# A change to a kernel

A Trainium2 kernel in Tile. Each change is traced through the code before it is run; then its result is given, and at the end why.

## The kernel

This version passes the check below. Parts that the changes do not touch are left out, as marked.

~~~python
from contextlib import ExitStack
from collections import deque
import numpy as np
import concourse.bass as bass
import concourse.tile as tile
from concourse import mybir
F32 = mybir.dt.float32
F32R = mybir.dt.float32r
BF16 = mybir.dt.bfloat16
AF = mybir.ActivationFunctionType
ALU = mybir.AluOpType
AX = mybir.AxisListType
PSUM = bass.MemoryType.PSUM
DRAM = bass.MemoryType.DRAM
P = 128
D = 256
H = 16
C = 16
E = 8
HID = 128
QC = 512
TQ = QC // P
VW = 4 * (C + 1) + 15
# ... lines 24 to 38 stand in the diff
        nonlocal at
        a = np.broadcast_to(np.asarray(a, np.float32), (P, np.shape(a)[-1]))
        cols[name] = (at, at + a.shape[1])
        parts.append(a)
        at += a.shape[1]
    i = np.arange(P)
    put("ident", np.eye(P))
    put("ones", np.ones((P, P)))
    e = np.arange(E)
# ... lines 48 to 53 stand in the diff
def pad_array(L):
    pad = np.zeros((32, L), np.float32)
    pad[15] = 1.0
    return pad
def body(tc, B, L, cols, x, wqkv, bqk, wst, bst, bv, wo, bo, wg, w1, w2, w3, sw1, sw2, sw3, ebias, cst, pad, out):
    nc = tc.nc
    V, S, G, T = nc.vector, nc.scalar, nc.gpsimd, nc.tensor
    nchunk = B * L // QC
    NT = B * L // P
    NK = L // P
    NKC = L // QC
    NPER = L // QC
    MXS = 2 * 4 * 2 * NKC // NK
    ctx = ExitStack()
    pool = lambda name, bufs=1, space=None: ctx.enter_context(
        tc.tile_pool(name=name, bufs=bufs, **({"space": space} if space else {})))
    cp = pool("const")
    sb = pool("sb")
# ... lines 72 to 75 left out
    def mtile(name):
        return ps_m.tile([P, 512], F32, tag="m", name=name)
    NOSYNC = mybir.DependencyInfo(mybir.DependencyClass.NoSync, mybir.DependencyReason.DATA)
    chain = [None]
    def core(ins):
        if chain[0] is not None:
            tc.add_manual_dep(ins.ins, chain[0], NOSYNC, reason="order")
        chain[0] = ins.ins.name
    def rows(t, c):
        return t[c * QC:(c + 1) * QC, :].rearrange("(t p) d -> p t d", p=P)
    def xtile(name):
        return sb.tile([P, TQ, D], F32, tag="x", name=name, bufs=3)
    def f4(name, dt=F32):
        return sb.tile([P, 2, QC], dt, tag="f4", name=name, bufs=3)
    def hl(name, tag="hl", bufs=4):
        return [sb.tile([P, 2, QC], F32R, tag=tag, name=f"{name}{q}", bufs=bufs) for q in "hl"]
    xin = {}
    def load_x(ch, **kw):
        xin[ch] = sb.tile([P, TQ, D], F32, name=f"x_{ch}", **(kw or dict(tag="x", bufs=3)))
        nc.sync.dma_start(xin[ch], rows(x, ch))
    load_x(0)
    cs = cp.tile([P, cst.shape[1]], F32, tag="cs", name="cs")
    K = {n: cs[:, a:b] for n, (a, b) in cols.items()}
    ident = K["ident"]
# ... lines 100 to 103 left out
    def split(name, tmp, out=None):
        h, l = out or [cp.tile([P, 2, tmp.shape[2]], F32R, tag=f"{name}{q}", name=f"{name}{q}") for q in "hl"]
        S.copy(h, tmp)
        V.tensor_tensor(l, tmp, h.bitcast(F32), ALU.subtract)
        return h, l
# ... lines 109 to 117 left out
    t_v = load_w(wqkv[:, 512:768], "vst", 2)
    load_x(2)
    b_qk = small("b_qk", bqk, [P, 4])
    b_o = small("b_o", bo.partition_broadcast(P), [P, D])
    bvc = small("bvc", bv, [P, 2])
    wob = sb.tile([P, 2, QC], F32, tag="et", name="wob", bufs=6)
# ... lines 124 to 132 left out
    kst = [cp.tile([P, 2, L], F32R, tag=f"kst{i}", name=f"kst{i}") for i in range(2)]
    qst = [cp.tile([P, 2, QC], F32R, tag=f"qst{i}", name=f"qst{i}") for i in range(3)]
    kd = [dr.tile([H, 64, L], F32, tag=f"kd{i}", name=f"kd{i}") for i in range(2)]
    qd = [dr.tile([H, 64, L], F32, tag=f"qd{i}", name=f"qd{i}") for i in range(2)]
# ... lines 137 to 141 left out
    def fill_rows(t, r0, h0, h1, tok=slice(0, L)):
        src = pad[r0:r0 + 16, tok]
        nc.sync.dma_start(t[h0:h1, 48:64, tok], src.unsqueeze(0).broadcast_to([h1 - h0, 16, src.shape[1]]))
    def layernorm(X, Y, name):
        st = sb.tile([P, TQ, 6], F32, tag="bnst", name=f"st_{name}", bufs=2)
# ... lines 147 to 152 left out
        V.tensor_scalar(rs[:, 0, :], mv[:, :, 1], EPS, None, ALU.add)
        G.tensor_tensor(rs[:, 0, :], rs[:, 0, :], nhalf, ALU.pow)
        yield
        V.scalar_tensor_tensor(rs[:, 1, :], mv[:, :, 0], -1.0, rs[:, 0, :], ALU.mult, ALU.mult)
        yield
        for i in range(TQ):
# ... lines 159 to 176 stand in the diff
                G.tensor_tensor(l[:, c, :], f[:, c, :], h[:, c, :].bitcast(F32), ALU.subtract)
            yield
        return h, l
    mark = {}
    def wait(n):
# ... lines 182 to 188 stand in the diff
        tok = slice(c * QC, (c + 1) * QC)
        pp = (alloc or mtile)(f"pp_{n}")
# ... lines 191 to 206 stand in the diff
            nc.sync.dma_start(dst[h0:h0 + 8, 16 * r:16 * r + 16, tok], src.bitcast(F32))
# ... lines 208 to 215 stand in the diff
            mm3(pv[:, j * D:(j + 1) * D], xT, w_v, slice(i * P, (i + 1) * P), slice(0, D))
        if alloc:
            yield
        for j in range(2):
            S.copy(vt[:, :, j, 0:68].rearrange("p g (h c) -> p g h c", c=17)[:, :, :, 0:16],
                   pv[:, j * D:(j + 1) * D].rearrange("p (g h c) -> p g h c", g=4, c=16))
        k0 = c * TQ + 2 * half
        nc.sync.dma_start(vd[b % 2][:, :, k0:k0 + 2, :], vt)
    xls = {}
    def norm(b, c):
# ... lines 226 to 233 stand in the diff
        for i in range(TQ):
            G.tensor_tensor(X[:, i, :], X[:, i, :], xl[:, i, :], ALU.add)
            if i % 2:
                yield
        for i in range(TQ):
            G.tensor_tensor(X[:, i, :], X[:, i, :], b_o, ALU.add)
            if i % 2:
                yield
# ... lines 242 to 250 stand in the diff
            yield
        for half in range(2):
            yield from v_proj(b, c, half)
            yield
        yield from residual(b, c)
        del xTs[b, c]
    oh = cp.tile([P, NT, 2, E], BF16, tag="oh", name="oh")
    wgt = cp.tile([P, NT, 2], F32, tag="wgt", name="wgt")
    def route(ch, x2T):
# ... lines 260 to 286 left out
        s4 = sel.rearrange("p t (g k) -> p t g k", k=2)
# ... lines 288 to 322 left out
    abT = cp.tile([P, E, 8], F32, tag="abT", name="abT")
    acc8 = cp.tile([8, D], F32, tag="acc8", name="acc8")
    x8 = cp.tile([P, 2, 8], F32, tag="x8", name="x8")
    def tables():
# ... lines 327 to 337 left out
        for e in range(E):
            if e + 1 < E:
                load(e + 1)
            yield from wait(3)
            pa = mtile(f"ta{e}")
# ... lines 343 to 349 left out
        G.tensor_tensor(abT, bT, aT[:, 0], ALU.mult)
        yield from wait(2)
        pt = mtile("tb")
        T.transpose(pt[:, 0:P], aT.rearrange("p d e j -> p (d e j)"), ident)
        for d in range(2):
            r0 = 64 * d
# ... lines 356 to 402 stand in the diff
            pt = mtile(f"mo_{g}")
# ... lines 404 to 410 stand in the diff
            pu = ps_st.tile([P, 2, QC], F32, tag="st", name=f"mu_{g}")
            for q in range(4):
                for h, a in enumerate((ah, al)):
                    T.matmul(pu[:, q // 2, (q % 2) * 256:(q % 2 + 1) * 256], oT[:, q, :], r2(a), start=h == 0, stop=h == 1)
            th = ths[g] = sb.tile([P, GR, HID], F32, tag="et", name=f"mth_{g}", bufs=6)
            r0 = g * GR
            for q in range(4):
                S.activation(th[:, q, :], pu[:, 0, q * HID:(q + 1) * HID], AF.Sigmoid, scale=wf[:, r0 + q:r0 + q + 1])
            V.tensor_tensor(th[:, 4:8, :], pu[:, 1, :].rearrange("p (q h) -> p q h", q=4),
                            wf[:, r0 + 4:r0 + 8].unsqueeze(2).broadcast_to([P, 4, HID]), ALU.mult)
            S.activation(r2(th[:, 4:8, :]), r2(th[:, 4:8, :]), AF.Sigmoid)
# ... lines 422 to 444 stand in the diff
        n = f"{b}_{c}"
        w = H * QC // P
        s1 = sb.tile([P, w], F32, tag="s1", name=f"s1_{n}", bufs=1)[0:nh * QC // w, :]
        tok = slice(c * QC, (c + 1) * QC)
        nc.sync.dma_start(s1, ad[b % 2][0:nh, 16, tok].rearrange("h (a n) -> h a n", n=w))
        parts = [(t, min(P, 16 * nh - P * t)) for t in range(2) if 16 * nh > P * t]
        for t, np_ in parts:
            nc.sync.dma_start(aT[0:np_, t, :], ad[b % 2][8 * t:8 * t + np_ // 16, 0:16, tok])
        yield from wait(1 + lag)
# ... lines 454 to 456 left out
        rb = f4(f"rb_{n}")
        for t, np_ in parts:
            nc.sync.dma_start(rb[0:np_, t, :], rd[8 * t * QC:(8 * t + np_ // 16) * QC].rearrange("(h q) -> h q", q=QC)
                              .unsqueeze(1).broadcast_to([np_ // 16, 16, QC]))
        yield from wait(3 + lag)
        for t, np_ in parts:
# ... lines 463 to 469 stand in the diff
        R = xtile(f"res_{n}")
        nc.sync.dma_start(R, rows(resd, ch))
        if not fast:
            ahl = hl(f"at_{n}")
            yield from heads_in(b, c, H, f4(f"aT_{n}"), ahl, G, 3 if b == B - 1 else 0)
            yield from wait(2)
        x1 = sb.tile([P, TQ, D], F32, tag="x1", name=f"x1_{n}", bufs=2)
        for half in range(2):
            po = mtile(f"po_{n}_{half}")
            for j in range(2):
                i = 2 * half + j
                mm3(po[:, j * D:(j + 1) * D], ahl, W["w_o"], slice(i * P, (i + 1) * P), slice(0, D))
            V.tensor_tensor(r2(x1[:, 2 * half:2 * half + 2, :]), po, r2(R[:, 2 * half:2 * half + 2, :]), ALU.add)
            yield
# ... lines 484 to 490 stand in the diff
        n = f"{b}_{c}l"
        last["ahl"] = hl(f"at_{n}")
        yield from heads_in(b, c, H - 4, f4(f"aT_{n}"), last["ahl"], G, 3)
    def last_heads(ao):
        pt = mtile("lh0")
        for i in range(TQ):
# ... lines 497 to 499 left out
        at = sb.tile([P, TQ, P], F32, tag="qkf", name="lh_at", bufs=2)
        G.memset(at, 0.0)
        V.reciprocal(rc, p4[:, :, :, 16])
        V.tensor_tensor(at[:, :, 64:].rearrange("p t (h c) -> p t h c", c=16), p4[:, :, :, 0:16],
                        rc.unsqueeze(3).broadcast_to([P, TQ, 4, 16]), ALU.mult)
        pt = mtile("lh1")
        for i in range(TQ):
            T.transpose(pt[:, i * P:(i + 1) * P], at[:, i, :], ident)
# ... lines 508 to 516 stand in the diff
            th = sb.tile([P, QC], F32, tag="sth", name=f"th_{n}_{m}", bufs=2)
# ... lines 518 to 532 stand in the diff
        yield
        for half in range(2):
            pd = mtile(f"pd_{n}_{half}")
            for j in range(2):
                i = 2 * half + j
                mm3(pd[:, j * D:(j + 1) * D], hhl, W["s_2"], slice(i * P, (i + 1) * P), slice(0, D))
            xv = r2(x1[:, 2 * half:2 * half + 2, :])
            V.tensor_tensor(xv, pd, xv, ALU.add)
            yield
        if ch == 0:
            S.copy(acc8, x1[0:8, 0, :])
            nc.sync.dma_start(out[8:P, :], x1[8:P, 0, :])
# ... lines 545 to 562 stand in the diff
        if ch == 0:
# ... lines 564 to 589 stand in the diff
    units = [(b, g, c) for b in range(B - 1) for g in range(4) for c in range(NPER)]
    units += [(B - 1, g, c) for h in range(2) for g in range(4) for c in range(h * NPER // 2, (h + 1) * NPER // 2)]
    fresh = [u == 0 or units[u][:2] != units[u - 1][:2] for u in range(len(units))]
    kset = np.cumsum(fresh) - 1
    vst = {}
# ... lines 595 to 598 left out
        for t, src, new in ((qst[u % 3], qd[b % 2][4 * g:4 * g + 4, :, c * QC:(c + 1) * QC], True),
                            (kst[int(kset[u] % 2)], kd[b % 2][4 * g:4 * g + 4], fresh[u])):
            if new:
                nc.sync.dma_start(t.bitcast(F32), src.rearrange("(p h) r n -> (h r) p n", p=2))
    def load_v(u):
        b, g, c = units[u]
        if fresh[u]:
            vst[kset[u]] = sb.tile([P, NK, VW], F32, tag="vst", name=f"vst_{kset[u]}", bufs=2)
            mark["D"] = nc.sync.dma_start(vst[kset[u]], vd[b % 2][:, g]).ins
    later = deque()
    qz = []
    def mx_stream():
        for u in range(len(units)):
            ms = sb.tile([P, 4, TQ, NKC], F32, tag="ms", name=f"ms_{u}", bufs=2)
            for kc in range(NKC):
                for p in range(2):
                    kt_, qt_ = kq(u, p)
                    for qt in range(TQ):
                        for j in range(2):
                            pm = mtile(f"mx_{u}_{kc}{p}{qt}{j}")
                            r0 = 64 * j
                            keys = slice(kc * QC, (kc + 1) * QC)
                            if u == 0 and kc:
                                T.matmul(pm, qz[p][:, j, qt * P:(qt + 1) * P], kt_[:, keys], start=True, stop=True)
# ... lines 623 to 629 stand in the diff
    def finish_mx(u, ms):
        mm = sb.tile([P, 4 * TQ], F32, tag="mm", name=f"mm_{u}", bufs=2)
        V.tensor_reduce(mm, ms.rearrange("p h q k -> p (h q) k"), AX.X, ALU.max)
        def tr():
            pt = mtile(f"mt_{u}")
            ins = T.transpose(pt[0:4 * TQ, 0:P], mm, ident).ins
            mr = sb.tile([4 * TQ, P], F32R, tag="mr", name=f"mr_{u}", bufs=2)
# ... lines 637 to 655 stand in the diff
    ps_p4 = ps_p.__enter__()
    def alloc(name):
        return ps_p4.tile([P, 512], F32, tag="p", name=name)
    def run(gen):
        for _ in gen:
            pass
    def stack(c, q, p, dst):
        n = f"{q}{c}{p}"
        ps = alloc(f"sk_{n}")
# ... lines 665 to 671 stand in the diff
        V.scalar_tensor_tensor(dst, hi.bitcast(F32), b_st[:, 4 + q:5 + q], f, ALU.mult, ALU.add)
    def key_stack(c, p):
        return stack(c, 0, p, kst[0][:, p, c * QC:(c + 1) * QC])
    def parts_of(name, tmp):
        t = sb.tile([P, 2, 2, D], F32R, tag="et", name=name, bufs=6)
        return split(name, tmp, (t[:, 0], t[:, 1]))
    def turn_half(c, half):
# ... lines 679 to 681 left out
        pt = alloc(f"pt_x0_{c}{half}")
        for i in range(TQ):
            T.transpose(pt[:, i * P:(i + 1) * P], xls[0, c][:, i, half * P:(half + 1) * P], ident)
        yield
        S.copy(h, pt)
# ... lines 687 to 693 stand in the diff
        pb0 = alloc("bo")
        for t in range(2):
            T.matmul(pb0[:, :D], wob[:, t, D:D + P], wob[:, t, 0:D], start=t == 0, stop=t == 1)
        yield
        V.tensor_tensor(b_o, pb0[:, :D], b_o, ALU.add)
# ... lines 699 to 705 left out
        for _ in range(n):
# ... lines 707 to 713 left out
        for gen, at in jobs:
            run(gen)
    def period(c, *more):
        jobs = []
        if c == 0:
            jobs += [(x, (2, 2)) for x in (sk[1], sq[1])] + [(spread_q(), (11, 12, 13, 14))]
        if c + 1 < NPER:
# ... lines 721 to 732 stand in the diff
    ordered = tc.manual_schedule(engines={ENG.Activation})
    ordered.__enter__()
    with tc.manual_schedule(engines={ENG.PE, ENG.DVE, ENG.Pool}):
        for i in range(2):
            qz.append(sb.tile([P, 2, QC], F32R, tag="et", name=f"qz{i}", bufs=6))
            G.memset(r2(qz[i]).bitcast(F32), 0.0)
        res = [residual(0, c) for c in range(4)]
        ln = [norm(0, c) for c in range(3)]
        th = [turn_half(0, h) for h in range(2)]
# ... lines 742 to 747 stand in the diff
        for _ in range(2):
            steps(th[0])
            steps(th[1])
# ... lines 751 to 756 stand in the diff
        steps(ln[1])
        steps(sk[0])
        steps(sq[0])
        steps(sq[1])
        steps(sq[0])
        run(ln[1])
# ... lines 763 to 771 stand in the diff
        period(1, (qp(1, 0), (3, 6)), (ln[3], range(1, 11)), (res[2], (5, 6)), (res[1], range(8, 16)))
        fill_rows(qd[0], 16, 0, 4)
        load_unit(1)
        period(2, (qp(0, 0), (3, 6)), (qp(0, 2), (14, 15)), (res[3], (5, 6)), (res[2], range(8, 16)))
        period(3, (qp(1, 2), (4, 6)), (qp(2, 0), (7, 9)), (qp(2, 2), (10, 12)), (res[3], range(7, 16)))
# ... lines 777 to 779 left out
        for k in range(LEAD0 * MXS):
            next(mxs, None)
            if k in (1, 5):
                next(p30, None)
            if k in (7, 11):
                next(p32, None)
        run(p30)
        run(p32)
# ... lines 788 to 818 stand in the diff
    ready = []
    av = None
    def do_av():
        nonlocal av
        while ready:
            u, kt, es = ready.pop(0)
# ... lines 825 to 827 left out
            for q in range(4):
                core(T.matmul(av[32 * q:32 * q + 32, :], vst[kset[u]][:, kt, 17 * q:17 * q + 32], es[q // 2][:, q % 2, :],
                              start=kt == 0, stop=kt == NK - 1, tile_position=(0, 32 * q)))
            if kt == NK - 1:
                finish_unit(u, av)
                if b == B - 1 and g == 3 and u < len(units) - 1:
                    queue.append(post(b, c))
# ... lines 835 to 861 stand in the diff
                    st = ps_st.tile([P, 2, QC], F32, tag="st", name=f"st_{u}_{kt}_{p}")
                    for j in range(2):
# ... lines 864 to 873 stand in the diff
                elif op == "L":
                    for _ in range(len(later)):
                        left, run = later.popleft()
                        if left <= 0:
                            run()
# ... lines 879 to 895 stand in the diff
            if kt == NK // 2 and u + 1 < len(units):
                load_v(u + 1)
    drain()
# ... lines 899 to 908 stand in the diff
    for q, b0 in enumerate((256, 0)):
        t[q, :, :, 0:3] = b[b0:b0 + 64].reshape(2, 2, 1, 16)
    t[0, :, :, 3, 15] = 1.0
    r = np.arange(P) % 64 // 16
    return np.concatenate([t.reshape(4, P).T] + [-(r == k)[:, None].astype(np.float32) for k in (2, 1)], 1)
# ... lines 914 to 942 left out
def kernel(**inputs):
# ... lines 944 to 946 left out
    B, L, _ = inputs["L0_attn_x"].shape
# ... lines 948 to 952 left out
        body(tc, B, L, cols, out=out, **args)
    r = run_bass_kernel_spmd(nc, [a], core_ids=[0])
    return r.results[0]["out"].reshape(B, L, D)
~~~

## The check

Each version is built for the chip and then run in the instruction-level simulator with its race detector on. The run must end, and the outputs must be finite and agree with the reference within bounds. A version can fail by a data race, a semaphore race, a deadlock, NaN or inf, wrong values, a read of memory that it has not written, or a refusal by the build. The simulator fills memory that was never written with NaN and refuses most reads of bytes that still belong to an earlier tile. Tile gives a tile its slot at its first write; tiles of one tag take their slots in the order in which the code first writes them, while other ready work may be reordered; a deadlock over slots is found when the kernel is built. The race detector takes semaphore waits and drains, with what follows from them, as order. Queue order serves between TensorE's matmuls and transposes, except in the row-tile case below; on another engine it does not order a compute instruction's write after an earlier compute instruction's read, whatever the distance. It also counts as data races, when nothing orders them, two engines on one PSUM bank and 32-partition quadrant, reads included; two matmuls from different row tiles of one tiling mode into one bank and quadrant; and two Pool instructions in which different Q7 cores both read or both write the same 16 partitions, the cores being counted from each operand's start partition. A wait on an engine's compute instruction covers its earlier compute instructions. Most reads of SBUF or PSUM bytes last written under another tensor's name are refused, padding included.

## Change 1, to the kernel above

~~~diff
--- before.py
+++ after.py
@@ -24,15 +24,11 @@
 EPS = 1e-5
 SCALE = 1.0 / 16.0
 BIG = 3e38
+LEAD = 4
+LEAD0 = 3
 PACE = 0.5
-CHAIN = 1
-LWAIT = 1
-LEADN = 4
-LEAD0 = 3
-LOADK = 4
-MRQ = 0
-ORDU = 4
-PAT = ("S M1 X S M1 A M1 L X M1",)
+PACE_LAST = 0.6
+OPS = "S M X S M A M L X M".split()
 def const_array(rows):
     cols, at, parts = {}, 0, []
     def put(name, a):
@@ -48,6 +44,9 @@
     put("tri8", (e[None, :] < e[:, None]).astype(np.float32).reshape(1, -1))
     g = np.arange(4)
     put("tri4", (g[None, :] < g[:, None]).astype(np.float32).reshape(1, -1))
+    put("below", (i[:, None] < np.arange(E + 1)[None, :]).astype(np.float32))
+    put("pair", (i[:, None] % 64 == np.arange(64)[None, :]).astype(np.float32))
+    put("eight", (i[:, None] % 32 == np.arange(8)[None, :]).astype(np.float32))
     nt = rows // P
     put("rows", (2 * (np.arange(nt)[None, :, None] * P + i[:, None, None]) + np.arange(2)[None, None, :]).reshape(P, -1))
     return np.ascontiguousarray(np.concatenate(parts, 1)), cols
@@ -159,18 +158,17 @@
             S.activation(Y[:, i, :], X[:, i, :], AF.Identity, scale=rs[:, 0, i:i + 1], bias=rs[:, 1, i:i + 1])
             if i % 2:
                 yield
-    def to_channels(src, name, keep=None, alloc=None, fast=False, space=()):
-        f = keep if keep is not None or fast else f4(f"f_{name}")
-        h, l = hl(f"t_{name}", *space)
+    def to_channels(src, name, keep=None, fast=False, out=None):
+        f = keep if keep is not None else f4(f"f_{name}")
+        h, l = out or hl(f"t_{name}")
         for c in range(2):
-            pt = (alloc or mtile)(f"pt_{name}{c}")
+            pt = mtile(f"pt_{name}{c}")
             for i in range(TQ):
                 T.transpose(pt[:, i * P:(i + 1) * P], src[:, i, c * P:(c + 1) * P], ident)
             if fast:
+                S.copy(f[:, c, :], pt)
                 S.copy(h[:, c, :], pt)
                 V.tensor_tensor(l[:, c, :], pt, h[:, c, :].bitcast(F32), ALU.subtract)
-                if keep is not None:
-                    S.copy(f[:, c, :], pt)
             else:
                 S.copy(f[:, c, :], pt)
                 S.copy(h[:, c, :], f[:, c, :])
@@ -182,7 +180,10 @@
         for _ in range(n):
             yield
     xTs = {}
-    def qk_proj(b, c, m, alloc=None, fast=False):
+    vts = [cp.tile([P, 4, 2, VW], F32, tag=f"vt{i}", name=f"vt{i}") for i in range(2)]
+    for t in vts:
+        G.memset(t, 1.0)
+    def qk_proj(b, c, m, alloc=None):
         n = f"{b}_{c}_{m}"
         xT = xTs[b, c]
         w = w_k if m >= 2 else w_q
@@ -191,16 +192,12 @@
         mm3(pp, w, xT, slice((m % 2) * P, (m % 2 + 1) * P), slice(0, QC))
         if alloc:
             yield
-        hi = sb.tile([P, QC], F32R, tag="hi", name=f"hi_{n}", bufs=2)
-        lo = sb.tile([P, QC], F32R, tag="lo", name=f"lo_{n}", bufs=2)
-        if fast:
-            S.activation(hi, pp, AF.Identity, bias=b_qk[:, m:m + 1])
-            V.scalar_tensor_tensor(lo, pp, b_qk[:, m:m + 1], hi.bitcast(F32), ALU.add, ALU.subtract)
-        else:
-            f = sb.tile([P, QC], F32, tag="qkf", name=f"qkf_{n}", bufs=2)
-            S.activation(f, pp, AF.Identity, bias=b_qk[:, m:m + 1])
-            S.copy(hi, f)
-            mark["G"] = G.tensor_tensor(lo, f, hi.bitcast(F32), ALU.subtract).ins
+        hi = sb.tile([P, QC], F32R, tag="hi", name=f"hi_{n}", bufs=3)
+        lo = sb.tile([P, QC], F32R, tag="lo", name=f"lo_{n}", bufs=3)
+        f = sb.tile([P, QC], F32, tag="qkf", name=f"qkf_{n}", bufs=2)
+        S.activation(f, pp, AF.Identity, bias=b_qk[:, m:m + 1])
+        S.copy(hi, f)
+        mark["G"] = G.tensor_tensor(lo, f, hi.bitcast(F32), ALU.subtract).ins
         h0 = 8 * (m % 2)
         dst = (kd if m >= 2 else qd)[b % 2]
         for r, src in enumerate((hi, hi, lo) if m >= 2 else (hi, lo, hi)):
@@ -208,8 +205,7 @@
     def v_proj(b, c, half, alloc=None):
         n = f"{b}_{c}_{half}"
         xT = xTs[b, c]
-        vt = sb.tile([P, 4, 2, VW], F32, tag="vt", name=f"vt_{n}", bufs=2)
-        G.memset(vt, 1.0)
+        vt = vts[half]
         pv = (alloc or mtile)(f"pv_{n}")
         for j in range(2):
             i = 2 * half + j
@@ -226,8 +222,6 @@
         n = f"{b}_{c}"
         xls[b, c] = sb.tile([P, TQ, D], F32, tag="xn", name=f"xl_{n}", bufs=2)
         yield from layernorm(xin[b * NPER + c], xls[b, c], f"a{n}")
-    def turn(b, c, alloc=None, fast=False, space=()):
-        xTs[b, c] = yield from to_channels(xls[b, c], f"x{b}_{c}", alloc=alloc, fast=fast, space=space)
     def residual(b, c):
         ch = b * NPER + c
         X, xl = xin.pop(ch), xls.pop((b, c))
@@ -242,9 +236,9 @@
         nc.sync.dma_start(rows(resd, ch), X)
     def qkv(b, c):
         load_x(b * NPER + c)
-        yield
+        yield from wait(4)
         yield from norm(b, c)
-        yield from turn(b, c)
+        xTs[b, c] = yield from to_channels(xls[b, c], f"x{b}_{c}")
         yield
         for m in (2, 3, 0, 1):
             yield from qk_proj(b, c, m)
@@ -356,47 +350,51 @@
             S.copy(ah[r0:r0 + 64, d, :], pt[r0:r0 + 64, 0:P])
             V.tensor_tensor(al[r0:r0 + 64, d, :], pt[r0:r0 + 64, 0:P], ah[r0:r0 + 64, d, :].bitcast(F32), ALU.subtract)
         yield
+    NR = 2 * NT
+    NR0 = NR - 2 * TQ
+    of = oh.rearrange("p t s e -> p (t s) e")
+    wf = wgt.rearrange("p t s -> p (t s)")
+    M = {}
+    def moe_first():
+        cs_ = sb.tile([P, 2, E], F32, tag="m_cs", name="m_cs", bufs=1)
+        wsq = sb.tile([P, NR], F32, tag="m_wsq", name="m_wsq", bufs=1)
+        oj = sb.tile([P, NR, E], F32, tag="x", name="m_oj", bufs=3)
+        M.update(cs=cs_, wsq=wsq, oj=oj)
+        moe_rows(0, NR0, 0)
+        yield
+    def moe_rows(r0, r1, k):
+        cs_, wsq, oj = M["cs"], M["wsq"], M["oj"]
+        V.tensor_reduce(cs_[:, k, :], of[:, r0:r1, :].rearrange("p r e -> p e r"), AX.X, ALU.add)
+        G.tensor_tensor(wsq[:, r0:r1], wf[:, r0:r1], wf[:, r0:r1], ALU.mult)
+        G.tensor_tensor(oj[:, r0:r1, :], of[:, r0:r1, :], wsq[:, r0:r1].unsqueeze(2).broadcast_to([P, r1 - r0, E]), ALU.mult)
     def moe():
-        r = lambda nm, shape, dt=F32: sb.tile(shape, dt, tag="m_" + nm, name=f"m_{nm}", bufs=1)
-        big = lambda nm, shape: sb.tile(shape, F32, tag="x", name=f"m_{nm}", bufs=3)
-        cs_ = r("cs", [P, E])
-        V.tensor_reduce(cs_, oh.rearrange("p t s e -> p e (t s)"), AX.X, ALU.add)
+        moe_rows(NR0, NR, 1)
+        cs_, oj = M["cs"], M["oj"]
         pc = mtile("m_pc")
-        T.matmul(pc[:, 0:E], K["ones"], cs_, start=True, stop=True)
-        st = r("st", [P, 2, E + 1])
-        G.memset(st, 0.0)
-        V.tensor_copy(st[:, 0, 1:E + 1], pc[:, 0:E])
-        cur = 0
-        for d in (1, 2, 4):
-            o, c = st[:, 1 - cur], st[:, cur]
-            V.tensor_copy(o[:, 0:d + 1], c[:, 0:d + 1])
-            V.tensor_tensor(o[:, d + 1:], c[:, d + 1:], c[:, 1:E + 1 - d], ALU.add)
-            cur = 1 - cur
-        cum = st[:, cur]
-        NR = 2 * NT
-        of = oh.rearrange("p t s e -> p (t s) e")
-        wf = wgt.rearrange("p t s -> p (t s)")
-        wsq = r("wsq", [P, NR])
-        G.tensor_tensor(wsq, wf, wf, ALU.mult)
-        oj = big("oj", [P, NR, E])
-        G.tensor_tensor(oj, of, wsq.unsqueeze(2).broadcast_to([P, NR, E]), ALU.mult)
-        ge = sb.tile([P, NR, E + 1], F32, tag="vst", name="m_ge", bufs=2)
-        V.tensor_tensor(ge, K["rows"].unsqueeze(2).broadcast_to([P, NR, E + 1]),
-                        cum.unsqueeze(1).broadcast_to([P, NR, E + 1]), ALU.is_ge)
-        oe = big("oe", [P, NR, E])
-        V.tensor_tensor(oe, ge[:, :, 0:E], ge[:, :, 1:E + 1], ALU.subtract)
-        w_2 = [sb.tile([P, 4, D], F32, tag="x1", name=f"m_w2{h}", bufs=2) for h in range(2)]
-        for h in range(2):
-            nc.sync.dma_start(w_2[h], w2[4 * h:4 * h + 4].rearrange("e p n -> p e n"))
-        yield
+        for k in range(2):
+            T.matmul(pc[0:E, 0:P], cs_[:, k, :], K["ones"], start=k == 0, stop=k == 1)
+        tot = sb.tile([E, P], F32, tag="mr", name="m_tot", bufs=2)
+        V.tensor_copy(tot, pc[0:E, 0:P])
+        cum = mtile("m_cum")
+        T.matmul(cum[:, 0:E + 1], tot, K["below"][0:E, :], start=True, stop=True)
+        ge = sb.tile([P, NR, E + 1], BF16, tag="vst", name="m_ge", bufs=2)
+        oe = sb.tile([P, NR, E], BF16, tag="x", name="m_oe", bufs=3)
+        gb = sb.tile([P, E, 32], F32, tag="qkf", name="m_gb", bufs=2)
+        G.memset(gb, 0.0)
+        w_2 = []
         pg = ps_av.tile([P, QC], F32, tag="av", name="pg")
         GR = 8
         NG = NR // GR
         ows, oTs, ths = {}, {}, {}
+        def ranges(r0, r1):
+            n = r1 - r0
+            V.tensor_tensor(ge[:, r0:r1], K["rows"][:, r0:r1].unsqueeze(2).broadcast_to([P, n, E + 1]),
+                            cum[:, 0:E + 1].unsqueeze(1).broadcast_to([P, n, E + 1]), ALU.is_ge)
+            V.tensor_tensor(oe[:, r0:r1], ge[:, r0:r1, 0:E], ge[:, r0:r1, 1:E + 1], ALU.subtract)
         def pick(g):
             sl = slice(g * GR, (g + 1) * GR)
-            ob = sb.tile([P, GR, E, 8], BF16, tag="vt", name=f"ob_{g}", bufs=2)
-            ow = ows[g] = sb.tile([P, GR, E, 8], F32, tag=("qkf", "lo")[g % 2], name=f"ow_{g}", bufs=2)
+            ob = sb.tile([P, GR, E, 8], BF16, tag="xn", name=f"ob_{g}", bufs=2)
+            ow = ows[g] = sb.tile([P, GR, E, 8], F32, tag="lo", name=f"ow_{g}", bufs=3)
             ee = oe[:, sl, :].unsqueeze(3).broadcast_to([P, GR, E, 8])
             V.tensor_tensor(ob, ee, of[:, sl, :].unsqueeze(2).broadcast_to([P, GR, E, 8]), ALU.mult)
             G.tensor_tensor(ow, ee, oj[:, sl, :].unsqueeze(2).broadcast_to([P, GR, E, 8]), ALU.mult)
@@ -404,7 +402,7 @@
             obf = ob.rearrange("p r e j -> p (r e j)")
             for q in range(GR // 2):
                 T.matmul(pt[:, q * P:(q + 1) * P], obf[:, q * P:(q + 1) * P], identb, start=True, stop=True)
-            oT = oTs[g] = sb.tile([P, GR // 2, P], F32R, tag="hi", name=f"oT_{g}", bufs=2)
+            oT = oTs[g] = sb.tile([P, GR // 2, P], F32R, tag="hi", name=f"oT_{g}", bufs=3)
             V.tensor_copy(r2(oT), pt)
         def hidden(g):
             oT = oTs.pop(g)
@@ -422,23 +420,38 @@
         def gather(g):
             th, ow = ths.pop(g), ows.pop(g)
             for q in range(GR):
-                ri = g * GR + q
-                T.matmul(pg[:, 0:64], th[:, q, :], ow[:, q].rearrange("p e j -> p (e j)"),
-                         start=ri == 0, stop=ri == NR - 1)
+                k = 64 * (q % 2)
+                T.matmul(pg[k:k + 64, 0:HID], ow[:, q].rearrange("p e j -> p (e j)"), th[:, q, :],
+                         start=g == 0 and q < 2, stop=g == NG - 1 and q >= GR - 2, tile_position=(0, k))
+        STEP = 4
         for g in range(NG + 2):
+            if g % STEP == 0 and g < NG:
+                ranges(g * GR, min(NR, (g + STEP) * GR))
             if g < NG:
                 pick(g)
             if 1 <= g <= NG:
                 hidden(g - 1)
             if g >= 2:
                 gather(g - 2)
-            yield
-        gb = r("gb", [P, E, 8])
-        V.tensor_tensor(gb, pg[:, 0:64].rearrange("p (e j) -> p e j", e=E), abT, ALU.mult)
+            if g == NG // 2:
+                for h in range(2):
+                    w_2.append(f4(f"w2_{h}").rearrange("p t (e n) -> p (t e) n", n=D))
+                    nc.sync.dma_start(w_2[h], w2[4 * h:4 * h + 4].rearrange("e p n -> p e n"))
+            yield
+        sg = sb.tile([P, HID], F32, tag="mr", name="m_sg", bufs=2)
+        V.tensor_copy(sg, pg[:, 0:HID])
+        ph = mtile("m_ph")
+        T.matmul(ph[:, 0:64], sg, K["pair"], start=True, stop=True)
+        V.tensor_tensor(gb[:, :, 0:8], ph[:, 0:64].rearrange("p (e j) -> p e j", e=E), abT, ALU.mult)
         pr = mtile("m_pr")
         for e in range(E):
-            T.matmul(pr[0:8, 0:D], gb[:, e, :], w_2[e // 4][:, e % 4, :], start=e == 0, stop=e == E - 1)
-        V.tensor_tensor(acc8, pr[0:8, 0:D], acc8, ALU.add)
+            k = 32 * (e % 4)
+            T.matmul(pr[k:k + 32, 0:D], gb[:, e, :], w_2[e // 4][:, e % 4, :], start=e < 4, stop=e >= 4, tile_position=(0, k))
+        s4 = sb.tile([P, D], F32, tag="qkf", name="m_s4", bufs=2)
+        V.tensor_copy(s4, pr[:, 0:D])
+        po = mtile("m_po")
+        T.matmul(po[0:8, 0:D], K["eight"], s4, start=True, stop=True)
+        V.tensor_tensor(acc8, po[0:8, 0:D], acc8, ALU.add)
         nc.sync.dma_start(out[0:8, :], acc8)
         yield
     def heads_in(b, c, nh, aT, ahl, eng, lag):
@@ -463,7 +476,7 @@
             eng.tensor_tensor(aT[0:np_, t, :], aT[0:np_, t, :], rb[0:np_, t, :], ALU.mult)
             S.copy(ahl[0][0:np_, t, :], aT[0:np_, t, :])
             eng.tensor_tensor(ahl[1][0:np_, t, :], aT[0:np_, t, :], ahl[0][0:np_, t, :].bitcast(F32), ALU.subtract)
-    def post_a(b, c, ahl=None):
+    def post_a(b, c, ahl=None, space=None):
         ch = b * NPER + c
         n = f"{b}_{c}"
         fast = ahl is not None
@@ -484,7 +497,7 @@
         x2 = sb.tile([P, TQ, D], F32, tag="xn", name=f"x2_{n}", bufs=2)
         yield from layernorm(x1, x2, f"b{n}")
         x2T = f4(f"x2T_{n}")
-        x2hl = yield from to_channels(x2, f"x2{n}", keep=x2T, fast=fast)
+        x2hl = yield from to_channels(x2, f"x2{n}", keep=x2T, fast=fast, out=space)
         return ch, n, x1, x2T, x2hl
     last = {}
     def post_first(b, c):
@@ -508,9 +521,9 @@
         h, l = last["ahl"]
         S.copy(h[64:, 1, :], pt[64:, :])
         V.tensor_tensor(l[64:, 1, :], pt[64:, :], h[64:, 1, :].bitcast(F32), ALU.subtract)
-    def post_b(ch, n, x1, x2T, x2hl, rt, eng=G):
+    def post_b(ch, n, x1, x2T, x2hl, rt, eng=G, hhl=None):
         hT = f4(f"hT_{n}")
-        hhl = hl(f"hT_{n}")
+        hhl = hhl or hl(f"hT_{n}")
         for m in range(2):
             pa = mtile(f"pa_{n}_{m}")
             mm3(pa, W["s_1"], x2hl, slice(m * P, (m + 1) * P), slice(0, QC))
@@ -518,15 +531,24 @@
             S.activation(th, pa, AF.Tanh, scale=0.5)
             if eng is G:
                 yield
-            V.scalar_tensor_tensor(th, th, 1.0, pa, ALU.add, ALU.mult)
+            if eng is None:
+                S.copy(hT[:, m, :], pa)
+                G.tensor_tensor(th, th, K["ones"][:, 0:1].broadcast_to([P, QC]), ALU.add)
+                G.tensor_tensor(th, th, hT[:, m, :], ALU.mult)
+            else:
+                V.scalar_tensor_tensor(th, th, 1.0, pa, ALU.add, ALU.mult)
             yield
             next(rt, None)
             yield
             pb = mtile(f"pb_{n}_{m}")
             mm3(pb, W["s_3"], x2hl, slice(m * P, (m + 1) * P), slice(0, QC))
-            V.scalar_tensor_tensor(hT[:, m, :], pb, 0.5, th, ALU.mult, ALU.mult)
+            if eng is None:
+                S.mul(hT[:, m, :], pb, 0.5)
+                G.tensor_tensor(hT[:, m, :], hT[:, m, :], th, ALU.mult)
+            else:
+                V.scalar_tensor_tensor(hT[:, m, :], pb, 0.5, th, ALU.mult, ALU.mult)
             S.copy(hhl[0][:, m, :], hT[:, m, :])
-            eng.tensor_tensor(hhl[1][:, m, :], hT[:, m, :], hhl[0][:, m, :].bitcast(F32), ALU.subtract)
+            (eng or G).tensor_tensor(hhl[1][:, m, :], hT[:, m, :], hhl[0][:, m, :].bitcast(F32), ALU.subtract)
             yield
             next(rt, None)
             yield
@@ -545,18 +567,11 @@
             nc.sync.dma_start(out[P:QC, :].rearrange("(t p) d -> p t d", p=P), x1[:, 1:, :])
         else:
             nc.sync.dma_start(rows(out, ch), x1)
-    def both(a, b):
-        live = [a, b]
-        while live:
-            for g in list(live):
-                try:
-                    next(g)
-                except StopIteration:
-                    live.remove(g)
-            yield
+    def spare(i):
+        t = kst[1 - int(kset[-1] % 2)][:, i // 2, (i % 2) * 2 * QC:(i % 2 + 1) * 2 * QC]
+        return t.rearrange("p (t n) -> p t n", t=2)
     def post(b, c):
-        end = b * NPER + c == nchunk - 1
-        p = yield from post_a(b, c, last.get("ahl") if end else None)
+        p = yield from post_a(b, c)
         ch, x2T = p[0], p[3]
         rt = route(ch, x2T)
         next(rt)
@@ -564,26 +579,38 @@
             G.tensor_copy(x8, x2T[:, :, 0:8])
             if B == 1:
                 queue.append(tables())
-        if not end:
-            yield
+        yield
+        if ch == nchunk - 2:
+            yield from rt
+            yield from moe_first()
+            last["p"] = p
+        else:
             yield from post_b(*p, rt)
             yield from rt
-        else:
-            for _ in rt:
-                pass
-            yield from both(moe(), post_b(*p, iter(()), V))
+    def finish():
+        def front():
+            p = last["q"] = yield from post_a(B - 1, NPER - 1, last["ahl"], (spare(0), spare(1)))
+            yield from route(p[0], p[3])
+            yield from moe()
+        def behind():
+            yield from post_b(*last["p"], iter(()), G, (spare(2), spare(3)))
+            while "q" not in last:
+                yield
+            yield from post_b(*last["q"], iter(()), None)
+        live = [front(), behind()]
+        while live:
+            for g in list(live):
+                try:
+                    next(g)
+                except StopIteration:
+                    live.remove(g)
     queue = deque()
-    floor = []
-    def pump(k=1):
-        with ExitStack() as es:
-            for m in floor:
-                es.enter_context(tc.issue_after(m))
-            while k > 0 and queue:
-                try:
-                    next(queue[0])
-                    k -= 1
-                except StopIteration:
-                    queue.popleft()
+    def pump():
+        while queue:
+            try:
+                return next(queue[0])
+            except StopIteration:
+                queue.popleft()
     def drain(gen=None):
         while queue and (gen is None or gen in queue):
             pump()
@@ -623,7 +650,7 @@
                             else:
                                 core(T.matmul(pm, qt_[r0:r0 + 63, qt * P:(qt + 1) * P], kt_[r0:r0 + 63, keys],
                                               start=True, stop=True))
-                            mark["V"] = V.tensor_reduce(ms[:, 2 * j + p, qt, kc:kc + 1], pm, AX.X, ALU.max).ins
+                            V.tensor_reduce(ms[:, 2 * j + p, qt, kc:kc + 1], pm, AX.X, ALU.max)
                             if (p, qt, kc, j) == (1, TQ - 1, NKC - 1, 1):
                                 finish_mx(u, ms)
                             yield
@@ -637,19 +664,19 @@
             S.activation(mr, pt[0:4 * TQ, 0:P], AF.Copy, scale=-1.0)
             for j in range(2):
                 r0 = 64 * j + 63
-                (nc.scalar if MRQ == 2 or MRQ and u == 0 else nc.sync).dma_start(
+                nc.sync.dma_start(
                     qst[u % 3][r0:r0 + 1].bitcast(F32).rearrange("o p (a n) -> o (p a) n", n=P),
                     mr[2 * TQ * j:2 * TQ * j + 2 * TQ, :].bitcast(F32))
             return ins
-        later.append((LWAIT, tr))
+        later.append((1, tr))
     def finish_unit(u, av):
         b, g, c = units[u]
         if u == len(units) - 1:
-            ao = sb.tile([P, QC], F32, tag="ao", name=f"ao_{u}", bufs=2)
+            ao = sb.tile([P, QC], F32, tag="ao", name=f"ao_{u}", bufs=1)
             S.copy(ao, av)
             last_heads(ao)
             return
-        ao = sb.tile([P, QC], F32, tag="ao", name=f"ao_{u}", bufs=2)
+        ao = sb.tile([P, QC], F32, tag="ao", name=f"ao_{u}", bufs=1)
         S.copy(ao, av)
         nc.sync.dma_start(ad[b % 2][4 * g:4 * g + 4, :, c * QC:(c + 1) * QC].rearrange("h r n -> (h r) n"), ao)
     ps_p = tc.tile_pool(name="ps_p", bufs=4, space=PSUM)
@@ -665,7 +692,7 @@
         mm3(ps, first[q], xTs[0, c], slice(p * P, (p + 1) * P), slice(0, QC))
         yield
         f = sb.tile([P, QC], F32, tag="qkf", name=f"sf_{n}", bufs=2)
-        hi = sb.tile([P, QC], F32R, tag="hi", name=f"sh_{n}", bufs=2)
+        hi = sb.tile([P, QC], F32R, tag="hi", name=f"sh_{n}", bufs=3)
         S.activation(f, ps, AF.Identity, bias=b_st[:, 2 * q + p:2 * q + p + 1])
         S.copy(hi, f)
         yield
@@ -687,7 +714,7 @@
         if c == 0:
             V.tensor_tensor(l, pt, h.bitcast(F32), ALU.subtract)
         else:
-            f = sb.tile([P, QC], F32, tag="lo", name=f"f_x0_{c}{half}", bufs=2)
+            f = sb.tile([P, QC], F32, tag="lo", name=f"f_x0_{c}{half}", bufs=3)
             S.copy(f, pt)
             G.tensor_tensor(l, f, h.bitcast(F32), ALU.subtract)
     def bias_o():
@@ -721,12 +748,13 @@
             for h in range(2):
                 jobs.append((turn_half(c + 1, h), (h, h + 2)))
             for p in range(2):
-                jobs.append((key_stack(c + 1, p), (6 + 2 * p, 8 + 2 * p, 9 + 2 * p)))
+                k = (6 if c else 10) + 2 * p
+                jobs.append((key_stack(c + 1, p), (k, k + 2, k + 3)))
         for h in range(2):
-            jobs.append((v_proj(0, c, h, alloc), (10 + 2 * h, 12 + 2 * h) if c + 1 < NPER else (2 * h, 2 + 2 * h)))
+            k = (5, 10, 10, 0)[c] + 2 * h
+            jobs.append((v_proj(0, c, h, alloc), (k, k + 2)))
         weave(*jobs, *more)
     mxs = mx_stream()
-    LEAD = LEADN
     first = [None, None]
     W = {}
     ENG = mybir.EngineType
@@ -742,6 +770,7 @@
         sk = [key_stack(0, p) for p in range(2)]
         sq = [stack(0, 1, p, qst[0][:, p, :]) for p in range(2)]
         steps(ln[0], 6)
+        w_v = cp.tile([P, 2, D], F32R, tag="w_vh", name="w_vh"), cp.tile([P, 2, D], F32R, tag="w_vl", name="w_vl")
         first[0] = parts_of("f_k", t_k)
         run(ln[0])
         steps(ln[1], 5)
@@ -751,6 +780,7 @@
         steps(res[0], 2)
         steps(sk[0])
         first[1] = parts_of("f_q", t_q)
+        split("w_v", t_v, w_v)
         steps(sq[0])
         steps(sk[0])
         steps(sk[1])
@@ -763,9 +793,8 @@
         G.tensor_copy(wob[:, :, D:D + P], bvc.unsqueeze(2).broadcast_to([P, 2, P]))
         steps(sk[1])
         steps(sq[1])
-        w_v = split("w_v", t_v)
         qp = lambda c, m: qk_proj(0, c, m, alloc)
-        period(0, (res[1], (1, 2)), (ln[2], range(1, 11)), (bias_o(), (3, 5)), (res[0], range(8, 16)))
+        period(0, (res[1], (5, 6)), (ln[2], range(1, 11)), (bias_o(), (3, 5)), (res[0], range(8, 16)))
         w_q = split("w_q", t_qk[:, :, 0:D])
         w_k = split("w_k", t_qk[:, :, D:2 * D])
         ln.append(norm(0, 3))
@@ -788,31 +817,32 @@
         chain[0] = None
     ps_p.__exit__(None, None, None)
     ps_st = pool("ps_st", 2, PSUM)
-    floor[:] = [mark["G"], mark["V"]]
     def rest():
         for c, m in [(c, m) for m in (1, 3) for c in range(4)]:
             yield from qk_proj(0, c, m)
             yield
         for c in range(4):
             del xTs[0, c]
+    def fill(i, h0, h1):
+        with tc.issue_after(mark["D"]):
+            fill_rows(kd[i], 0, h0, h1)
+            fill_rows(qd[i], 16, h0, h1)
+        yield
     def setup():
-        yield
-        for i in range(2):
-            with tc.issue_after(mark["D"]):
-                fill_rows(kd[i], 0, 0, H)
-                fill_rows(qd[i], 16, 0 if i else 4, H)
-            yield
-        with tc.issue_after(mark["G"]):
-            G.memset(w_g, 0.0)
-            G.tensor_copy(identb, ident)
+        yield from fill(0, 8, H)
+        G.memset(w_g, 0.0)
+        G.tensor_copy(identb, ident)
         nc.sync.dma_start(w_g[:, :, 0:E], wg.rearrange("(t p) n -> p t n", p=P))
         nc.sync.dma_start(e_b, ebias.partition_broadcast(P))
         for n, src in (("w_o", wo), ("s_1", sw1), ("s_3", sw3), ("s_2", sw2)):
             t = load_w(src, "sth", 2)
-            yield from wait(3)
-            with tc.issue_after(mark["V"]):
-                W[n] = split(n, t)
-            yield
+            yield from wait(4)
+            W[n] = split(n, t)
+            yield
+        with tc.issue_after(mark["D"]):
+            fill_rows(kd[0], 0, 0, 4)
+        for h in (0, 8):
+            yield from fill(1, h, h + 8)
     w_g = cp.tile([P, 2, 32], F32, tag="w_g", name="w_g")
     e_b = cp.tile([P, E], F32, tag="e_b", name="e_b")
     identb = cp.tile([P, P], BF16, tag="identb", name="identb")
@@ -835,27 +865,29 @@
                 if u == len(units) - 2:
                     queue.append(post_first(B - 1, NPER - 1))
     nqkv = {}
-    credit = [0.0]
+    credit = 0
     behind = [None] * ((LEAD - LEAD0) * MXS)
     queue.append(rest())
-    queue.append(setup())
+    queue.append(fill(0, 4, 8))
     for u, (b, g, c) in enumerate(units):
-        if u == 2:
-            floor.clear()
-        if u == ORDU:
+        if u == 1:
+            queue.append(setup())
+        if u == 4:
             ordered.__exit__(None, None, None)
         if u % 4 == 0:
             w = u % (4 * NPER) // 4
             if b + 1 < B and w < NPER:
                 nqkv[b + 1] = qkv(b + 1, w)
                 queue.append(nqkv[b + 1])
-            if b and w < NPER:
+            if b and b < B - 1 and w < NPER:
                 queue.append(post(b - 1, w))
-            if B > 1 and b == B - 1 and w == 0:
+            if b and b == B - 1 and w == 0:
+                for k in range(NPER):
+                    queue.append(post(b - 1, k))
                 queue.append(tables())
         for kt in range(NK):
             es = []
-            for op in PAT[kt % len(PAT)].split():
+            for op in OPS:
                 if op == "S":
                     p = len(es)
                     kt_, qt_ = kq(u, p)
@@ -864,10 +896,10 @@
                         r0 = 64 * j
                         core(T.matmul(st[:, j, :], kt_[r0:r0 + 64, kt * P:(kt + 1) * P], qt_[r0:r0 + 64, :], start=True, stop=True))
                     et = sb.tile([P, 2, QC], F32, tag="et", name=f"et_{u}_{kt}_{p}", bufs=6)
-                    mark["S"] = S.activation(et, st, AF.Exp, scale=SCALE).ins
+                    S.activation(et, st, AF.Exp, scale=SCALE)
                     es.append(et)
-                elif op[0] == "M":
-                    for _ in range(int(op[1:]) * MXS // 4):
+                elif op == "M":
+                    for _ in range(MXS // 4):
                         next(mxs, None)
                 elif op == "A":
                     do_av()
@@ -879,17 +911,17 @@
                         else:
                             later.append((left - 1, run))
                 elif op == "X":
-                    credit[0] += 2.0 if u >= len(units) - 2 else PACE
-                    while credit[0] >= 1:
-                        credit[0] -= 1
-                        pump(1)
+                    credit += 2 if u >= len(units) - 2 else PACE_LAST if b == B - 1 else PACE
+                    while credit >= 1:
+                        credit -= 1
+                        pump()
             ready.append((u, kt, es))
             if behind and kt > 2:
                 behind.pop()
                 next(mxs, None)
             if u + 2 < len(units):
                 same = units[u + 2][0] == units[u][0] or units[u + 2][0] not in nqkv
-                if kt == (LOADK if same else NK - LEAD - 1):
+                if kt == (4 if same else NK - LEAD - 1):
                     if not same:
                         drain(nqkv[units[u + 2][0]])
                     load_unit(u + 2)
@@ -899,10 +931,7 @@
     do_av()
     while later:
         later.popleft()[1]()
-    queue.append(post(B - 1, NPER - 1))
-    drain()
-    if ORDU >= len(units):
-        ordered.__exit__(None, None, None)
+    finish()
     ctx.close()
 def stack_bias(b):
     t = np.zeros((2, 2, 2, 4, 16), np.float32)
~~~

### Trace

1. Hunks in order.
- Constants: `LEAD`, `PACE_LAST`, `OPS`; `below`, `pair`, `eight` add 81 columns to `cs`.
- `to_channels`: `out=` pair; the fast path always fills `f`.
- `vts`: two persistent tiles replace tag `vt`; `hi`, `lo` get 3 slots.
- `qkv`: `wait(4)`; `turn` inlined.
- `moe_first`, `moe_rows`, `moe`: `cum` by matmul in an `m` slot; BF16 `ge`, `oe`; column-tiled `pg`, `pr`; `w_2` in `f4`; tags `xn`, `lo`, `qkf`, `mr`.
- `post_a`, `post_b`: `space`, `hhl`, an `eng is None` path.
- `spare`, `post`, `finish`, `pump`: the tail uses the idle `kst`; `floor` goes.
- `ao` drops to one slot.
- Prologue: steps retimed; `w_v` split earlier.
- `fill`, `setup`, main loop: pad rows in pieces; last-batch posts queued together.

2. Sizes. Four periods give NPER=4, L=2048, NK=16, MXS=4. B is not printed. With PACE 0.5 and two `X` ops there is one pump per kt. The removed `floor` carried NoSync edges only, so no wait goes with it.

3. Are pad rows 48:64 written before `load_unit` reads them? `rest()` yields 8 times, so pump 9 of u=0 runs `fill(0, 4, 8)`. Heads 4:8 are read by `load_unit(4)` at u=2, kt=4. `qkv(1,0)` takes about 24 pumps (the layernorm yields are partly left out), so `setup` starts near u=2 with `fill(0, 8, H)`. The reader is `load_unit(8)` at u=6. `setup` takes 1+20+2=23 pumps and ends near u=4, while `kd[1]`, `qd[1]` are first loaded at u=14. For `kd[0]` heads 0:4, unit 0 is built by `key_stack` and units 1 to 3 are not `fresh`, so the first read is in batch 2. The earlier setter of `mark["D"]` is left out.

4. `vts`. `G.memset(t, 1.0)` covers all 83 columns once. The copies touch columns 0:16 of each group of 17, so column 16 and the padding 68:83 stay 1.0 under the same name. The next copy follows the `vd` DMA as a write-after-read on one tile, which Tile tracks.

5. Prologue. `split("w_v", t_v, w_v)` is now traced before `period(0)`, whose `v_proj` starts at step 5. In period 0 the `ps_p` tiles live over steps 0–2, 1–3, 3–5, 5–7, 7–9, 10–12 and 12–14, plus the two stacks freed at step 2: at most 4 of 4. `key_stack(1, 1)` ends at step 15; the body of `weave` is left out. `res[1]` holds `xls[0,1]` to step 6, and `xls[0,2]` takes the `xn` slot of `xls[0,0]`, whose two reading steps ran in `steps(res[0], 2)`.

6. Who writes `oh` before `moe_first` reads rows 0:NR0? The queue is first-in first-out: posts of batch B-2, `tables`, then `post(B-1,0)`, `(B-1,1)`, `(B-1,2)`. For ch = nchunk-2, `yield from rt` precedes `moe_first`. NR0 = NR-8 leaves out the last chunk's 4×2 rows, which `front` routes before `moe_rows(NR0, NR, 1)`. `last["p"]` and `last["ahl"]` are set by the end of `drain()` at the latest, ahead of the final `do_av()` and `finish()`.

7. `cum`. `pc[0:8, 0:128]` is `cs_[:,k,:]`ᵀ·ones, with `start=k == 0`: expert totals, repeated over the columns. `tot` copies only those 8 partitions. `tot`ᵀ·`below[0:8]` gives cum[p,j] = the sum over i<j, 9 columns, cum[:,0]=0, equal to the old scan. `ge` and `oe` hold 0 or 1, exact in BF16. `ranges` runs at g=0,4,8,… for rows 0:32, 32:64,…; `pick(3)` reads 24:32 and `pick(4)` follows the second call. The last call is clipped by `min(NR, …)`. On a 9-column fp32 output the Trainium skill gives only the upper limit of 512, so this operand goes forward as a residual build risk.

8. Do two groups in one bank clear each other's bits? The Trainium skill, "PSUM — Partial Sum Buffer", states that a starting matmul clears the bank only on the quadrants it writes, and that groups in different quadrants are independent. In `gather`, even q writes partitions 0:64 and odd q writes 64:128; `start=g == 0 and q < 2` starts each half once. All use row position 0, so no row tiles differ, and the column position equals the output's start partition. `sg` reads `pg[:, 0:128]`, fully written. `sg`ᵀ·`pair` adds both halves into [hid, 64], the old layout. `gb` is zeroed and then filled in columns 0:8. `pr` quadrant e%4 starts at e<4 and adds at e≥4, covering 128 partitions, and `eight` sums rows j, 32+j, 64+j, 96+j into row j.

9. Tail slots.
- `x` (3): `oj`, `R`, `oe`.
- `x1` (2): the two last chunks.
- `hl` (4): `x2hl` of p and `last["ahl"]`; q's `hhl` needs two, which `po` and p's `s_3` matmuls free without depending on it.
- `f4` (3): `hT` of p and `x2T` free early; `hT` of q and two `w2` remain.
- `lo` (3): `pick(g+2)` precedes `gather(g)`, three live.
- `qkf` (2): `gb`, `s4`. `mr` (2): `tot`, `sg`.
- `m`: the slot count is left out. `cum` holds one, but its readers need no later `m` tile, and `pa` is freed by ops that need nothing from `front`.
- `ao` (1): each copy follows the previous store DMA, which depends on the previous copy and, in the later batches, on earlier reads of `ad`.
No cycle forms among these.

10. `spare(i)`. It is `kst[other][:, i//2, 0:1024 or 1024:2048]` viewed as [P,2,512]: four disjoint F32R blocks inside L=2048. The last units read `kst[kset[-1] % 2]`. Both channel halves are written by `S.copy` and the subtract before `mm3` reads them, under the tile's own name, and the tile's history orders them after the earlier matmul reads.

11. Engines and values. In the fast path VectorE reads `pt` after `h`, which ScalarE writes after `f`, so that wait covers both ScalarE reads of the bank. With `eng is None`, only ScalarE reads `pa` and `pb`; Pool touches `th`, `hT`, `hhl`, `ones`, all SBUF from partition 0, so each Q7 core keeps its 16 partitions. The value is (th+1)·pa·0.5·pb, as before. `S.mul` overwrites `hT` after Pool's read of it, a tracked cross-engine edge.

12. Space. `hi` and `lo` add 4096 bytes, `ao` returns 2048, `cs` adds 324, `vts` equals `vt`, and small `m_` tags go. Growth is about 2 KiB; the total cannot be formed from the printed lines.

13. Weighing. No printed line leads to a fault. The riskiest new accesses are the pad rows, closed by `queue.append(fill(0, 4, 8))` running at u=0, and the split accumulation in `pg`, closed by `k = 64 * (q % 2)` with `start=g == 0 and q < 2`. What remains possible is, first, a refusal for SBUF space or an operand, then a slot deadlock in the omitted pools. The version is expected to pass.

Verdict before the run: it passes the check (chance of passing: 74 in 100).

### Result

The version passed the check.

## Why change 1 passed

A near version deadlocked:

~~~text
DeadlockException: Deadlock detected!
Tile s1_3_3_33358 (needed by I-33359, InstDMACopy from kernel.py::477) is waiting for a slot of tag 's1' of pool 'sb' (bufs=1); all of that tag's slots are held by m_wsq_33350.
If the tiles on a line above must be live at the same time, raise bufs= for their tag or give some of them another tag.
  line 997, in kernel: with tile.TileContext(nc) as tc:
~~~

From that version to this one (the hunks that bear on the fault; 23 others are left out):

~~~diff
--- before.py
+++ after.py
@@ -373,9 +357,6 @@
     M = {}
     def moe_first():
-        w_2 = M["w2"] = [qst[(len(units) + h) % 3].rearrange("p t (e n) -> p (t e) n", n=D).bitcast(F32) for h in range(2)]
-        for h in range(2):
-            nc.sync.dma_start(w_2[h], w2[4 * h:4 * h + 4].rearrange("e p n -> p e n"))
         cs_ = sb.tile([P, 2, E], F32, tag="m_cs", name="m_cs", bufs=1)
-        wsq = sb.tile([P, NR], F32, tag="s1", name="m_wsq", bufs=1)
+        wsq = sb.tile([P, NR], F32, tag="m_wsq", name="m_wsq", bufs=1)
         oj = sb.tile([P, NR, E], F32, tag="x", name="m_oj", bufs=3)
         M.update(cs=cs_, wsq=wsq, oj=oj)
~~~

The change splits the expert step in two. `moe_first` runs inside `post` for `ch == nchunk - 2` and writes `wsq[:, 0:NR0]`. The rest is written by `moe_rows(NR0, NR, 1)` in `finish()`. So `wsq`, `cs_` and `oj` stay live across `post_first` and the last `post_a`. The line that keeps this right is `tag="m_wsq"`: no other tile asks for that slot.

The near version had `tag="s1"` with `bufs=1`. `do_av` queues `post(b, c)` and then `post_first` at `u == len(units) - 2`, so `wsq` takes the slot first. `heads_in` then needs `s1_3_3`, which the message shows waiting on `m_wsq_33350`. I-33359 is likely `nc.sync.dma_start(s1, ad[...])`.

The message names waiter and holder; the code closes the cycle. `s1` feeds `last["ahl"]` (the link from `s1` to `rd` lies in lines 454 to 456, which are left out), then `post_a`, then `route`, then the second `moe_rows`. Only after that is `wsq` released.

The rule is the message's: tiles that must be live together need more slots or different tags. `oj` shares tag `x`, but 3 slots cover `oj`, `R` and `oe`. The build found the near version's deadlock, so no program came of it. This version was not run on a chip.

The trace in hindsight. Step 9 decided it, but incompletely: its list omits `wsq` and tag `s1`, the pair that deadlocked the near version. Step 13 named other accesses as riskiest.

Step 7 is false in "The last call is clipped": NR = 32·B and NG = 4·B, so the last `(g + STEP) * GR` equals NR (128, with B = 4 from the name `s1_3_3`) and `min` cuts nothing.

Step 5 is false in "plus the two stacks freed at step 2": `sk[1]` and `sq[1]` are each stepped twice before `period(0)`, so `S.activation(f, ps, ...)`, the only reader of their `ps_p` tiles, is already traced, and step 2 runs only the closing VectorE op on `hi` and `f`. The bound of 4 slots still holds.

Step 3 rested on estimated layernorm yields and the unseen setter of `mark["D"]`. Step 5 rested on the unseen `weave`, step 9 on the unseen `m` slot count. The pass settles SBUF space, the 9-column matmul output and the slot doubts for build and simulator only.

To carry over. When a change moves a tile's first write earlier than code that runs before its last use, list every tile of the same tag first written in between. Check that, beside the slot that the moved tile holds, `bufs` leaves room for those tiles on which the last use depends.
